# A change to a kernel

A Trainium2 kernel in raw Bass. Each change is traced through the code before it is run; then its result is given, and at the end why.

## The inputs

From the reference program:

~~~python
kernel_name = 'mk_perceiver_d1_seqx_r4_973fd2'
~~~

The reference program's inputs, by name, type and shape:

~~~text
x: float32 [16, 64, 512]
ctx_1024: float32 [16, 1601, 256]
L0_xattn_Wq: float32 [512, 512]
L0_xattn_bq: float32 [512]
L0_xattn_Wk: float32 [256, 512]
L0_xattn_bk: float32 [512]
L0_xattn_Wv: float32 [256, 512]
L0_xattn_bv: float32 [512]
L0_xattn_Wkv_dca: float32 [256, 1024]
L0_xattn_bkv_dca: float32 [1024]
L0_xattn_qn_w: float32 [32]
L0_xattn_qn_b: float32 [32]
L0_xattn_kn_w: float32 [32]
L0_xattn_kn_b: float32 [32]
L0_xattn_kn_dca_w: float32 [32]
L0_xattn_kn_dca_b: float32 [32]
L0_xattn_Wo: float32 [512, 512]
L0_xattn_bo: float32 [512]
L0_attn_Wq: float32 [512, 512]
L0_attn_Wk: float32 [512, 128]
L0_attn_Wv: float32 [512, 128]
L0_attn_Wo: float32 [512, 512]
L0_ffn_w_gate_router: float32 [8, 512]
L0_ffn_w_gate_proj: float32 [8, 192, 512]
L0_ffn_w_up_proj: float32 [8, 192, 512]
L0_ffn_w_down_proj: float32 [8, 512, 192]
~~~

## The kernel

This version passes the check below. Parts that the changes do not touch are left out, as marked.

~~~python
from contextlib import ExitStack
import concourse.bass as bass
from concourse import mybir
ALU = mybir.AluOpType
ACT = mybir.ActivationFunctionType
AX_X = mybir.AxisListType.X
F32 = mybir.dt.float32
F32R = mybir.dt.float32r
U32 = mybir.dt.uint32
I32 = mybir.dt.int32
P = 128
B, SQ, D = 16, 64, 512
SK, DC, DCA = 1601, 256, 16
H, HD = 16, 32
T = B * SQ
NT = T // P
KD = D // P
KC = DC // P
SM = SK - DCA
CH = -(-SM // P)
LAST = CH - 1
# ... lines 22 to 27 left out
E_, F = 8, 192
# ... lines 29 to 50 left out
        last = pe.transpose(bank[:, k * P:(k + 1) * P], src[:, k * P:(k + 1) * P], ident)
    return last
def product(pe, bank, lhs, rhs):
    n = rhs.shape[1]
    for k in range(n):
        last = pe.matmul(bank, lhs[:, k, :], rhs[:, k, :], start=(k == 0), stop=(k == n - 1))
    return last
# ... lines 58 to 62 left out
        last = pe.matmul(bank, lhs, rhs, start=(n == 0), stop=(n == len(todo) - 1))
    return last
def rsqrt_seed(nc, act, seed, log, v, eps, done, count):
    nc.scalar.activation(log, v, ACT.Ln, bias=eps).then_inc(done, 1)
# ... lines 67 to 78 left out
def load_context(sp, io, g, b, free=None):
# ... lines 80 to 85 left out
def prepare(nc, io, g, psum):
    with ExitStack() as ctx:
# ... lines 88 to 94 left out
        wq = sb("wq", [P, KD, D])
        yd = sb("yd", [P, KC, B * DCA])
        bq = sb("bq", [P, D])
        bkd = sb("bkd", [P, D])
# ... lines 99 to 118 left out
        norms = g.ctxT[0:1, 0, 1, 0:6 * HD].rearrange("p (n d) -> p n d", n=6)
        cross = g.ctxT[0:1, 0, 0, 0:8 * HD].rearrange("p (i n d) -> p i n d", i=2, n=4)
        peak = sb("peak", [1, 2, 4])
# ... lines 122 to 127 stand in the diff
            return i * 2 + (u + 1)
        with nc.Block() as block:
            @block.sync
            def _(sp):
                for n, (lo, hi) in enumerate(PARTS):
                    sp.dma_start(g.x[:, lo:hi, :], io["x"].rearrange("(t p) d -> p t d", p=P)[:, lo:hi, :]).then_inc(s[f"x{n}"], 16)
                    if n == 0:
                        sp.dma_start(wq[:], io["wq"].rearrange("(k p) n -> p k n", p=P)).then_inc(s["wq"], 16)
# ... lines 136 to 138 left out
                sp.dma_start(wk[:], io["wk"].rearrange("(k p) n -> p k n", p=P)).then_inc(s["wk"], 16)
# ... lines 140 to 145 stand in the diff
                sp.wait_ge(s["vd_out"], 32)
            @block.scalar
            def _(act):
# ... lines 149 to 158 stand in the diff
                for stage in ("xe", "qe", "qlog", "qseed"):
                    act.sem_inc(s[stage], 2)
# ... lines 161 to 164 left out
                def evac_xT(i, u):
                    act.wait_ge(s["trx"], done(i, u))
                    act.wait_ge(s["qp"], before(i, u))
                    nc.scalar.copy(xT[:, u], psum[:, u, :].rearrange("p (k t) -> p k t", k=KD)).then_inc(s["xe"], 1)
                def evac_heads(i, u, dst, w, b):
                    act.wait_ge(s["trq"], done(i, u))
                    nc.scalar.activation(dst, psum[:, 4 + u, :].rearrange("p (k t) -> p k t", k=GROUPS),
                                         ACT.Identity, scale=g.cols[:, w:w + 1], bias=g.cols[:, b:b + 1]).then_inc(s["qe"], 1)
                def evac_queries(i, u):
                    evac_heads(i, u, g.q[:, :, bass.ds((i * 2 + u) * P, P)], 0, 1)
                def seed(i, u):
                    act.wait_ge(s["qrd"], done(i, u))
                    act.wait_ge(s["qm"], before(i, u))
                    rsqrt_seed(nc, act, qseed[:, u], qlog[:, u], ss[:, u], g.cols[:, 8:9], s["qlog"],
# ... lines 179 to 184 stand in the diff
                seed(0, 1)
                def steps(i, more):
                    for u in range(2):
                        if more:
# ... lines 189 to 209 left out
            def _(pool):
                pool.sem_inc(s["qsq"], 2)
                def square(i, u):
                    pool.wait_ge(s["qb"], done(i, u))
# ... lines 214 to 225 left out
                pool.wait_ge(s["cols"], 16)
# ... lines 227 to 232 stand in the diff
                nc.gpsimd.tensor_copy(g.wv_hi[:], wv[:]).then_inc(s["wv_hi"], 1)
# ... lines 234 to 239 left out
                nc.gpsimd.tensor_tensor(g.wv_lo[:], wv[:], g.wv_hi[:].bitcast(F32), ALU.subtract).then_inc(s["wv_lo"], 1)
# ... lines 241 to 245 left out
            def _(dve):
# ... lines 247 to 253 left out
                def statistics(n):
                    lo, hi = PARTS[n]
                    dve.wait_ge(s[f"x{n}"], 16)
                    for t in range(lo, hi):
                        nc.vector.bn_stats(st[:, t, :], g.x[:, t, :]).then_inc(s["bs"], 1)
                    for t in range(lo, hi):
                        dve.wait_ge(s["bs"], t + 1)
                        nc.vector.bn_aggr(mv[:, t, :], st[:, t, :]).then_inc(s["ba"], 1)
                def x_rstd(n):
                    lo, hi = PARTS[n]
                    dve.wait_ge(s["rseed"], n + 1)
                    link(rsqrt_refine(nc, dve, rs[:, lo:hi], rtmp[:, lo:hi], mv[:, lo:hi, 1], LN_EPS, rseed[:, lo:hi],
                                      s["rn1"], s["rn2"], n + 1))
                def normalise_x(i, u):
                    t = i * 2 + u
                    dve.wait_ge(s["trx"], before(i, u))
                    nc.vector.tensor_scalar(xn[:, u], g.x[:, t, :], mv[:, t, 0:1], rs[:].unsqueeze(2)[:, t, :],
                                            ALU.subtract, ALU.mult).then_inc(s["xn"], 1)
                def center(w):
                    rows, n = w.shape[0], w.shape[1] // HD
                    sums = msum[:].rearrange("p k h -> p (k h)")[0:rows, 0:n]
                    link(nc.vector.tensor_reduce(sums, head_view(w), AX_X, ALU.add))
                    link(nc.vector.scalar_tensor_tensor(out=head_view(w), in0=spread(sums, HD), scalar=-1.0 / HD,
                                                        in1=head_view(w), op0=ALU.mult, op1=ALU.add))
# ... lines 278 to 295 stand in the diff
                        last = nc.vector.tensor_tensor(cross[:, n], norms[:, 2:6, :], norms[:, n:n + 1, :].to_broadcast([1, 4, HD]),
                                                       ALU.mult)
                    link(last)
                    link(nc.vector.tensor_tensor(cross, cross, cross, ALU.mult))
                    nc.vector.tensor_reduce(peak[:], cross, AX_X, ALU.max)
                    link(nc.vector.tensor_reduce(power[:], cross, AX_X, ALU.add))
                    link(nc.vector.tensor_scalar(power[:, 0, 0:4:2], peak[:, 0, 0:4:2], 1.25 * HD / 15, None, ALU.mult))
                    link(nc.vector.tensor_tensor(power[:, 0], power[:, 0], power[:, 1], ALU.add))
                    link(nc.vector.tensor_tensor(power[:, 0, 0:4:2], power[:, 0, 0:4:2], power[:, 0, 1:4:2], ALU.add))
# ... lines 305 to 311 stand in the diff
                    nc.vector.tensor_tensor(qc[:, u], psum[:, 2 + u, :], b, ALU.add).then_inc(s["qb"], 1)
# ... lines 313 to 316 left out
                def scale_heads(i, u):
# ... lines 318 to 322 left out
                    nc.vector.scalar_tensor_tensor(out=head_view(qn[:, u]), in0=head_view(qc[:, u]), scalar=HD ** 0.5,
                                                   in1=spread(qr[:, u], HD), op0=ALU.mult, op1=ALU.mult).then_inc(s["qm"], 1)
# ... lines 325 to 331 stand in the diff
                for u in range(2):
                    normalise_x(1, u)
                head_norm(0, bq[:])
# ... lines 335 to 340 left out
                dve.sem_inc(s["wkd_c"], 1)
                dve.wait_ge(s["bv"], 16)
                link(nc.vector.tensor_tensor(bvt[:], bvs[:, 0:KD], bvs[:, KD:2 * KD], ALU.add))
                nc.vector.tensor_copy(bvb[:], spread(bvt[:], P)).then_inc(s["bvb"], 1)
                head_norm(NT // 2 - 1, bq[:])
                dve.wait_ge(s["wk"], 16)
# ... lines 347 to 353 stand in the diff
            @block.tensor
            def _(pe):
                for stage in ("trx", "qp", "trq"):
                    pe.sem_inc(s[stage], 2)
# ... lines 358 to 362 left out
                def project(i, u):
                    pe.wait_ge(s["xe"], done(i, u))
                    pe.wait_ge(s["qb"], before(i, u))
                    product(pe, psum[:, 2 + u, :], xT[:, u], wq[:]).then_inc(s["qp"], 1)
# ... lines 367 to 370 left out
                def steps(i, heads, more):
                    for u in range(2):
                        project(i, u)
                        if more:
                            turn_x(i + 1, u)
                        if heads:
# ... lines 377 to 382 stand in the diff
                    steps(i, True, True)
                steps(NT // 2 - 1, True, False)
# ... lines 385 to 388 left out
                for u in range(2):
                    pe.wait_ge(s["qb"], before(i, u))
                    product(pe, psum[:, 2 + u, :], yd[:, :, u * P:(u + 1) * P], wkd[:]).then_inc(s["qp"], 1)
                    turn_heads(i - 1, u)
                for u in range(2):
                    product(pe, psum[:, 6 + u, :], yd[:, :, u * P:(u + 1) * P], wvd[:]).then_inc(s["vdp"], 1)
                pe.wait_ge(s["bvb"], 1)
                pe.wait_ge(s["wo"], 16)
# ... lines 397 to 401 left out
def score_maxima(nc, io, g, psum):
    K_BANK, TR_BANK, S_BANK, M_BANK = 0, 1, 2, 4
    ONE = 1
    with ExitStack() as ctx:
# ... lines 406 to 420 left out
        turned = sb("max_turned", [2 * PAIRS, P])
# ... lines 422 to 430 stand in the diff
                        chunk(b, c, P)
                    chunk(b, LAST, LM)
                    finish(b)
            eng.sem_inc(s["over"], ONE)
        def nothing(*_):
            pass
        with nc.Block() as block:
            @block.sync
            def _(sp):
                def chunk(b, c, w):
                    sp.wait_ge(s["krd"], step(b, c))
                    sp.sem_inc(s["gate_sp"], 1)
                    sp.dma_start(y[:, :, 0:w], io["y"][b].rearrange("(k p) t -> p k t", p=P)[:, :, bass.ds(c * P, w)])\
                        .then_inc(s["y"], 16)
                def finish(b):
                    sp.wait_ge(s["me"], b + 1)
                    sp.sem_inc(s["gate_sp"], 1)
                    sp.dma_start(io["shift"][b], turned[:]).then_inc(s["out"], 16)
# ... lines 449 to 455 stand in the diff
                    n = step(b, c)
# ... lines 457 to 466 left out
                def scores(w, keys):
# ... lines 468 to 471 left out
                    last.then_inc(s["sc"], 1)
                def start(b):
                    pe.wait_ge(s["q"], b * 4 + 4)
                    pe.sem_inc(s["gate"], 1)
                def finish(b):
                    pe.wait_ge(s["best"], (b + 1) * CH)
                    scores(DCA, g.kd[:, :, bass.ds(b * DCA, DCA)])
# ... lines 479 to 485 stand in the diff
                    n = step(b, c)
# ... lines 487 to 489 left out
                    nc.scalar.activation(kT[:, :, 0:w], psum[:, TR_BANK, :].rearrange("p (g t) -> p g t", g=GROUPS)[:, :, 0:w],
                                         ACT.Identity, scale=g.cols[:, 2:3], bias=g.cols[:, 3:4]).then_inc(s["ke"], 1)
                def finish(b):
# ... lines 493 to 499 stand in the diff
                    pool.sem_clear(sem)
                pool.wait_ge(s["over"], 4 * ONE)
            @block.vector
            def _(dve):
                links = s["link"]
                def start(b):
                    nc.vector.memset(queries[:], 0.0).then_inc(s["clear"], 1)
                    dve.wait_ge(s["clear"], b + 1)
                    for i in range(4):
                        rows, at = slice(i * HD, (i + 1) * HD), slice(i * SQ, (i + 1) * SQ)
                        nc.vector.tensor_copy(queries[rows, :, at], g.q[rows, :, bass.ds(b * SQ, SQ)]).then_inc(s["q"], 1)
                    nc.vector.memset(best[:, 0], MASKED).then_inc(s["fresh"], 1)
                def chunk(b, c, w):
# ... lines 513 to 525 left out
                    dve.wait_ge(s["sc"], b + n)
# ... lines 527 to 537 left out
                def finish(b):
                    dve.wait_ge(s["sc"], (b + 1) * (CH + 1))
                    reduce(best[:, 1], DCA).then_inc(s["second"], 1)
# ... lines 541 to 547 stand in the diff
        def sb(name, shape, dt=F32):
# ... lines 549 to 568 left out
        def buf(c):
            return 2 if c == LAST else c % 2
        def at(b, c):
            return (b, c) if c < CH else (b + 1, c - CH)
        def done(b, c):
# ... lines 574 to 593 stand in the diff
        with nc.Block() as block:
            @block.sync
            def _(sp):
# ... lines 597 to 601 left out
                def shifts(b):
                    if not isinstance(b, int):
                        sp.wait_ge(s["qb"], b * parts(True))
# ... lines 605 to 610 left out
                def batch(b, guarded):
# ... lines 612 to 614 left out
                    load_context(sp, io, g, b, free)
# ... lines 616 to 623 stand in the diff
                with sp.Else():
# ... lines 625 to 629 left out
            def _(act):
                act.preload_act_table_set(TABLES)
                for stage in ("ke", "ve", "ex", "klog", "kseed"):
                    act.sem_inc(s[stage], CH)
                act.sem_inc(s["yhi"], CH + EARLY)
                act.sem_inc(s["oe"], 1)
                def y_high(b, c):
                    b, c = at(b, c)
                    n = next(n for n, (lo, hi) in enumerate(LANDING) if lo <= c < hi)
                    w = min(P, SM - c * P)
# ... lines 640 to 645 stand in the diff
                    act.wait_ge(s["tr"], done(b, c))
                    act.wait_ge(s["klo"], before(b, c))
                    nc.scalar.activation(k32[:, buf(c), :, 0:w],
                                         psum[:, TR_BANK, :].rearrange("p (g t) -> p g t", g=GROUPS)[:, :, 0:w],
                                         ACT.Identity, scale=g.cols[:, 2:3], bias=g.cols[:, 3:4]).then_inc(s["ke"], 1)
                def v_evac(b, c):
# ... lines 652 to 655 left out
                    if c == LAST:
                        nc.scalar.copy(g.v_last[0:DCA_ROW, :, 0:PW - 1], bank[0:DCA_ROW]).then_inc(s["ve"], 1)
                    else:
                        nc.scalar.copy(g.v[:, buf(c), :, 0:PW - 1], bank).then_inc(s["ve"], 1)
# ... lines 660 to 665 left out
                def exps(b, c):
                    b, c = at(b, c)
                    act.wait_ge(s["sc"], done(b, c))
# ... lines 669 to 671 left out
                def o_evac(b):
                    act.wait_ge(s["pv"], done(b, LAST))
# ... lines 674 to 679 left out
                def ctx_evac(b):
                    act.wait_ge(s["ct"], b + 1)
# ... lines 682 to 687 stand in the diff
                    k_evac(0, 0)
                    v_evac(0, 1)
                    seed(0, 1)
# ... lines 691 to 696 stand in the diff
                            k_evac(b, c + 1)
                        if ahead(c, 2, room):
                            v_evac(b, c + 2)
                            seed(b, c + 2)
                        if c == LAST:
                            o_evac(b)
                        if ahead(c, 1, room):
# ... lines 704 to 710 stand in the diff
                pool.sem_inc(s["ksq"], CH)
                pool.sem_inc(s["ylo"], CH + EARLY)
                pool.sem_inc(s["on"], 1)
                def y_low(b, c):
# ... lines 715 to 718 left out
                    nc.gpsimd.tensor_tensor(g.y_lo[:, buf(c), :, 0:w], y[:, :, c * P:c * P + w],
                                            g.y_hi[:, buf(c), :, 0:w].bitcast(F32), ALU.subtract).then_inc(s["ylo"], 1)
                def square(b, c):
                    b, c = at(b, c)
                    pool.wait_ge(s["kb"], done(b, c))
                    pool.wait_ge(s["krd"], before(b, c))
                    nc.gpsimd.tensor_tensor(sq[:, buf(c)], kc[:, buf(c)], kc[:, buf(c)], ALU.mult).then_inc(s["ksq"], 1)
                def normalise(b):
                    pool.wait_ge(s["rc"], b + 1)
                    pool.wait_ge(s["ct"], b + 1)
                    for j in range(2):
                        rows = slice(j * SQ, (j + 1) * SQ)
                        for n, dst in enumerate((g.ctx, od)):
                            nc.gpsimd.tensor_tensor(dst[rows], o_sb[rows, :, n * PW + j * HD:n * PW + (j + 1) * HD],
                                                    rinv[rows, :, n:n + 1].to_broadcast([SQ, PAIRS, HD]),
                                                    ALU.mult).then_inc(s["onp"], 1)
                    pool.wait_ge(s["onp"], b * 4 + 4)
                    nc.gpsimd.tensor_tensor(g.ctx[:], g.ctx[:], od[:], ALU.add).then_inc(s["on"], 1)
                def first(guarded):
                    square(0, 0)
                    y_low(0, 2)
                    square(0, 1)
                def steps(b, room, guarded):
                    for c in range(CH):
                        if ahead(c, 3, room):
                            y_low(b, c + 3)
                        if ahead(c, 2, room):
# ... lines 746 to 752 stand in the diff
                    dve.sem_inc(s[stage], CH)
                def k_bias(b, c):
                    b, c = at(b, c)
                    dve.wait_ge(s["kp"], done(b, c))
                    dve.wait_ge(s["km"], before(b, c))
                    nc.vector.tensor_tensor(kc[:, buf(c)], psum[:, K_BANK, :], g.bk[:], ALU.add).then_inc(s["kb"], 1)
# ... lines 759 to 773 left out
                def k_split(b, c):
# ... lines 775 to 779 left out
                    dve.wait_ge(s["sc"], before(b, c))
# ... lines 781 to 792 stand in the diff
                    if guarded:
                        dve.wait_ge(s["shift"], b * 16 + 16)
                        nc.vector.tensor_copy(shift[:], shift_raw[:]).then_inc(s["qb"], 1)
                def second_keys(b):
                    dve.wait_ge(s["sc"], done(b, -1))
# ... lines 798 to 801 left out
                    nc.vector.tensor_tensor(lo, kd, hi.bitcast(F32), ALU.subtract).then_inc(s["kd"], 1)
                def first(guarded):
# ... lines 804 to 810 stand in the diff
                    k_bias(0, 1)
                    k_split(0, 0)
                    k_reduce(0, 1)
                    k_norm(0, 1)
# ... lines 815 to 821 stand in the diff
                            k_split(b, c + 1)
                        if ahead(c, 2, room):
# ... lines 824 to 827 left out
# ... lines 828 to 834 stand in the diff
                    pe.sem_inc(s[stage], CH)
                def project(b, c, bank, w_hi, w_lo, free, stage):
                    b, c = at(b, c)
# ... lines 838 to 854 left out
                def scores(b, c, guarded):
                    b, c = at(b, c)
                    pe.wait_ge(s["khi"], done(b, c))
                    pe.wait_ge(s["klo"], done(b, c))
                    pe.wait_ge(s["ex"], done(b, c - 1))
                    if c == 0:
                        pe.wait_ge(s["qb"], b * parts(guarded) + parts(guarded))
                    if c == 0 and guarded:
                        pe.wait_ge(s["selected"], 1)
                    if c == LAST:
                        pe.wait_ge(s["kd"], b * 2 + 2)
                    for n in range(GROUPS):
                        out = psum[:, S_BANK + n // 2, (n % 2) * 4 * SQ:(n % 2 + 1) * 4 * SQ]
# ... lines 868 to 870 left out
                    last.then_inc(s["sc"], 1)
                def weighted(b, c):
                    pe.wait_ge(s["ex"], done(b, c))
                    pe.wait_ge(s["ve"], done(b, c))
# ... lines 875 to 891 left out
                def first(guarded):
# ... lines 893 to 898 left out
                def steps(b, room, guarded):
                    for c in range(CH):
# ... lines 901 to 907 left out
                        if ahead(c, 1, room):
# ... lines 909 to 915 stand in the diff
        return sp.dma_start(g.raw[:, n, :].rearrange("p (k n) -> p k n", k=KD),
# ... lines 917 to 922 left out
def self_attention(nc, io, g, psum):
    VW = HD + 1
    OP, TR, QB, KB, SB, PB = 0, 1, 2, 3, 4, 6
    with ExitStack() as ctx:
# ... lines 927 to 929 left out
        wo, wq, wk, wv, wo2, mask = g.wo, g.sa_wq, g.sa_wk, g.sa_wv, g.sa_wo, g.mask
        cx = sb("cx", [P, 2, KD, P])
# ... lines 932 to 950 left out
        def done(i, u):
            return i * 2 + (u + 3)
        def before(i, u):
            return i * 2 + (u + 1)
        def rounds(eng, steps):
            with eng.Fori(0, NT // 2 - 1) as i:
                steps(i, True)
            steps(NT // 2 - 1, False)
        def last_one(i, u):
            return i * 2 + (u + 2)
        with nc.Block() as block:
# ... lines 962 to 967 left out
            def _(pool):
                nc.gpsimd.memset(vv[:], 0.0).then_inc(s["zero"], 1)
                nc.gpsimd.memset(kT[:], 0.0).then_inc(s["set"], 1)
                pool.wait_ge(s["zero"], 1)
                for b in range(2):
                    pool.wait_ge(s["set"], b + 1)
                    nc.gpsimd.memset(vv[b * SQ:(b + 1) * SQ, :, :, :, b, HD].rearrange("p u j v -> p (u j) v"), 1.0).then_inc(s["set"], 1)
                pool.wait_ge(s["set"], 3)
                for n, (hi, lo) in enumerate(g.experts[0]):
# ... lines 977 to 980 left out
                    nc.gpsimd.tensor_tensor(lo, g.raw[:, n, :], hi.bitcast(F32), ALU.subtract)
            @block.scalar
            def _(act):
# ... lines 984 to 990 stand in the diff
                                   g.ctxT[:, :, :, bass.ds((i * 2 + u) * P + SQ, P)]).then_inc(s["cx"], 1)
# ... lines 992 to 996 left out
                def x_evac(i, u):
# ... lines 998 to 1001 left out
                    nc.scalar.copy(xT[:, u, :, P:P + SQ], bank[:, :, 0:SQ]).then_inc(s["xe"], 1)
                def qv_evac(i, u):
# ... lines 1004 to 1009 left out
                    for b in range(2):
                        rows = slice(b * SQ, (b + 1) * SQ)
# ... lines 1012 to 1018 left out
                def p_evac(i, u, n):
                    act.wait_ge(s[f"pt{n}"], done(i, u))
                    act.wait_ge(s["pv"], before(i, u))
                    nc.scalar.copy(pT[:, u, 4 * n:4 * n + 4, :],
                                   psum[:, (QB, KB)[n], :].rearrange("p (h t) -> p h t", h=4)).then_inc(s[f"pe{n}"], 1)
                def o_evac(i, u):
                    act.wait_ge(s["trc"], done(i, u))
                    act.wait_ge(s["op2"], before(i, u))
                    nc.scalar.copy(cT[:, u], psum[:, TR, :].rearrange("p (k t) -> p k t", k=KD)).then_inc(s["cte"], 1)
                for u in range(2):
                    ctx_chunk(0, u)
                seed(0, 0)
# ... lines 1031 to 1036 stand in the diff
                    if more:
                        for u in range(2):
# ... lines 1039 to 1050 stand in the diff
                    o_evac(i, 1)
                    if more:
                        x_evac(i + 1, 0)
                        x_evac(i + 1, 1)
                rounds(act, steps)
            @block.vector
# ... lines 1057 to 1063 stand in the diff
                    nc.vector.tensor_tensor(t1[:, u], psum[:, OP, :], g.bo[:], ALU.add).then_inc(s["tp"], 1)
                    dve.wait_ge(s["tp"], done(i, u))
                    x = g.x[:, i * 2 + u, :]
                    nc.vector.tensor_tensor(x, x, t1[:, u], ALU.add).then_inc(s["x1"], 1)
                def stats(i, u):
                    dve.wait_ge(s["x1"], done(i, u))
                    dve.wait_ge(s["ba"], before(i, u))
                    dve.sem_inc(s["gate"], 1)
# ... lines 1072 to 1074 left out
                    dve.sem_inc(s["gate"], 1)
# ... lines 1076 to 1084 left out
                def keys(i, u):
# ... lines 1086 to 1088 left out
                    for n in range(KV):
                        rows = slice(n * HD, (n + 1) * HD)
# ... lines 1091 to 1117 left out
                def residual2(i, u):
                    dve.wait_ge(s["op2"], done(i, u))
                    x = g.x[:, i * 2 + u, :]
                    nc.vector.tensor_tensor(x, x, psum[:, (OP, PB)[u], :], ALU.add).then_inc(s["x2"], 1)
                def stats2(i, u):
                    dve.wait_ge(s["x2"], done(i, u))
                    dve.sem_inc(s["gate"], 1)
                    nc.vector.bn_stats(g.st[:, i * 2 + u, :], g.x[:, i * 2 + u, :])
                def first_half(i, u):
                    residual(i, u)
                    stats(i, u)
# ... lines 1129 to 1134 stand in the diff
                    for u in range(2):
                        softmax(i, u)
                    if more:
# ... lines 1138 to 1146 left out
                rounds(dve, steps)
            @block.tensor
# ... lines 1149 to 1161 stand in the diff
                        pe.wait_ge(s["xe"], last_one(i, u))
                    else:
                        pe.wait_ge(s["cte"], last_one(i, u))
                    transposes(pe, psum[:, TR, :], xn[:, u, :], g.ident[:]).then_inc(s["trx"], 1)
                def qkv(i, u):
                    pe.wait_ge(s["xe"], done(i, u))
                    if u:
                        pe.wait_ge(s["qe"], last_one(i, u))
                    else:
                        pe.wait_ge(s["pe0"], last_one(i, u))
# ... lines 1172 to 1189 left out
                def scores(i, u):
# ... lines 1191 to 1193 left out
                    for n in range(GROUPS):
                        for j in range(2):
                            rows = slice(j * SQ, (j + 1) * SQ)
# ... lines 1197 to 1199 left out
                def turn_probs(i, u):
                    pe.wait_ge(s["ex"], done(i, u))
                    for n in range(2):
                        if u:
                            pe.wait_ge(s[f"pe{n}"], last_one(i, u))
                        elif n == 0:
                            pe.wait_ge(s["qe"], done(i, 1))
                        else:
                            pe.wait_ge(s["ke"], done(i, 1))
                        transposes(pe, psum[:, (QB, KB)[n], :],
                                   pr[:, u, 8 * n:8 * n + 8, :].rearrange("p h t -> p (h t)"), g.ident[:]).then_inc(s[f"pt{n}"], 1)
                def weighted(i, u):
# ... lines 1212 to 1215 left out
                    for p in range(PAIRS):
                        if p % 4 == 0:
                            pe.wait_ge(s[f"pe{p // 4}"], done(i, u))
                        for j in range(2):
                            rows = slice(j * SQ, (j + 1) * SQ)
# ... lines 1221 to 1223 left out
                def turn_out(i, u):
                    pe.wait_ge(s["co"], done(i, u))
                    if u:
                        pe.wait_ge(s["cte"], last_one(i, u))
# ... lines 1228 to 1230 left out
                def out_product2(i, u, more):
# ... lines 1232 to 1234 left out
                    elif more:
                        pe.wait_ge(s["tp"], done(i + 1, 1))
# ... lines 1237 to 1245 stand in the diff
                    qkv(i, 0)
                    qkv(i, 1)
# ... lines 1248 to 1261 stand in the diff
                        turn_x(i + 1, 0)
                    out_product2(i, 1, more)
                    if more:
                        turn_x(i + 1, 1)
                rounds(pe, steps)
def experts(nc, io, g, psum):
    UP, TR, DN = 2, 4, 6
    with ExitStack() as ctx:
# ... lines 1270 to 1283 left out
        sc = sb("moe_sc", [P, NT, E_])
# ... lines 1285 to 1302 left out
        def chunk(i, v, t):
# ... lines 1304 to 1494 left out
def build(nc, io):
    with ExitStack() as ctx:
        psum = ctx.enter_context(nc.psum_tensor("psum", [P, 8, 512], F32))
# ... lines 1498 to 1503 stand in the diff
        g.ident = sb(ctx, "ident_sb", [P, P])
# ... lines 1505 to 1518 left out
                g.guard = sb(xa, "guard", [1, 1], I32)
# ... lines 1520 to 1527 left out
                g.qbd_hi = sb(xa, "qbd_hi", [P, GROUPS, 4 * SQ], F32R)
                g.qbd_lo = sb(xa, "qbd_lo", [P, GROUPS, 4 * SQ], F32R)
# ... lines 1530 to 1543 left out
def kernel(**inputs):
# ... lines 1545 to 1556 left out
    rows = np.arange(P)
# ... lines 1558 to 1587 left out
    io = {k[3:]: nc.dram_tensor(k, v.shape, F32, kind="ExternalInput").ap() for k, v in arrays.items()}
# ... lines 1589 to 1594 left out
~~~

## The check

Each version is built for the chip and then run in the instruction-level simulator with its race detector on. The run must end, and the outputs must be finite and agree with the reference within bounds. A version can fail by a data race, a semaphore race, a deadlock, NaN or inf, wrong values, a read of memory that it has not written, or a refusal by the build. The simulator fills memory that was never written with NaN and refuses most reads of bytes that still belong to an earlier tile. The race detector takes semaphore waits and drains, with what follows from them, as order. Queue order serves between TensorE's matmuls and transposes, except in the row-tile case below; on another engine it does not order a compute instruction's write after an earlier compute instruction's read, whatever the distance. It also counts as data races, when nothing orders them, two engines on one PSUM bank and 32-partition quadrant, reads included; two matmuls from different row tiles of one tiling mode into one bank and quadrant; and two Pool instructions in which different Q7 cores both read or both write the same 16 partitions, the cores being counted from each operand's start partition. A wait on an engine's compute instruction covers its earlier compute instructions. Most reads of SBUF or PSUM bytes last written under another tensor's name are refused, padding included.

## Change 1, to the kernel above

~~~diff
--- before.py
+++ after.py
@@ -122,6 +122,10 @@
         power = sb("power", [1, 2, 4])
         vd = xn
         PARTS = ((0, 2), (2, NT))
+        def read_guard(eng, name):
+            eng.wait_ge(s["guard"], 1)
+            eng.sem_inc(s["guard_read"], 1)
+            g.guards[name] = eng.value_load(g.guard[0:1, 0:1], min_val=0, max_val=1)
         def done(i, u):
             return i * 2 + (u + 3)
         def before(i, u):
@@ -140,6 +144,7 @@
                 sp.dma_start(wv[:], io["wv"].rearrange("(k p) n -> p k n", p=P)).then_inc(s["wv"], 16)
                 sp.dma_start(g.wo[:], io["wo"].rearrange("k p n -> p k n")).then_inc(s["wo"], 16)
                 load_context(sp, io, g, 0)
+                read_guard(sp, "sp")
                 for u in range(2):
                     sp.wait_ge(s["vd"], u + 1)
                     sp.dma_start(io["vd"][u * P:(u + 1) * P, :], vd[:, u, :]).then_inc(s["vd_out"], 16)
@@ -149,10 +154,10 @@
                 act.preload_act_table_set(TABLES)
                 act.dma_start(g.ident[:], io["ident"]).then_inc(s["ident"], 16)
                 act.dma_start(g.cols[:], io["cols"]).then_inc(s["cols"], 16)
+                act.dma_start(norms, io["norms"].rearrange("p (n d) -> p n d", n=6)).then_inc(s["norms"], 16)
                 act.dma_start(bq[:], io["bq"].partition_broadcast(P)).then_inc(s["bq"], 16)
                 act.dma_start(bkd[:], io["bkd"].partition_broadcast(P)).then_inc(s["bias"], 16)
                 act.dma_start(g.bk[:], io["bk"].partition_broadcast(P)).then_inc(s["bias"], 16)
-                act.dma_start(norms, io["norms"].rearrange("p (n d) -> p n d", n=6)).then_inc(s["norms"], 16)
                 act.dma_start(bvs[:], io["bv"]).then_inc(s["bv"], 16)
                 act.dma_start(g.bo[:], io["bo"].partition_broadcast(P)).then_inc(s["bo"], 16)
                 act.wait_ge(s["cols"], 16)
@@ -179,6 +184,7 @@
                                done(i, u)).then_inc(s["qseed"], 1)
                 evac_xT(0, 0)
                 evac_xT(0, 1)
+                read_guard(act, "act")
                 evac_xT(1, 0)
                 evac_xT(1, 1)
                 seed(0, 0)
@@ -227,6 +233,7 @@
                 for n, col in enumerate((PW - 1, 2 * PW - 1)):
                     nc.gpsimd.tensor_tensor(g.v_last[:, :, col], g.v_last[:, :, col],
                                             g.cols[:, 6 + n:7 + n].to_broadcast([P, PAIRS]), ALU.add)
+                read_guard(pool, "pool")
                 square(0, 0)
                 square(0, 1)
                 pool.wait_ge(s["wv"], 16)
@@ -278,18 +285,6 @@
                 def split(hi, lo, w):
                     link(nc.vector.tensor_copy(hi, w))
                     nc.vector.tensor_tensor(lo, w, hi.bitcast(F32), ALU.subtract)
-                statistics(0)
-                x_rstd(0)
-                for u in range(2):
-                    normalise_x(0, u)
-                dve.wait_ge(s["bq"], 16)
-                center(bq[:])
-                dve.wait_ge(s["bias"], 32)
-                center(bkd[:])
-                center(g.bk[:])
-                dve.wait_ge(s["wq"], 16)
-                center(wq[:].rearrange("p k n -> p (k n)"))
-                dve.sem_inc(s["wq_c"], 1)
                 def score_range():
                     dve.wait_ge(s["norms"], 16)
                     for n in range(2):
@@ -305,7 +300,21 @@
                     link(nc.vector.tensor_tensor(power[:, 0, 0:1], power[:, 0, 0:1], power[:, 0, 2:3], ALU.max))
                     link(nc.vector.tensor_scalar(power[:, 0, 0:1], power[:, 0, 0:1], SAFE_SCORE ** 2 / (SCALE ** 2 * HD * 15),
                                                  None, ALU.is_gt))
-                    nc.vector.tensor_copy(g.guard[:], power[:, 0, 0:1])
+                    nc.vector.tensor_copy(g.guard[:], power[:, 0, 0:1]).then_inc(s["guard"], 1)
+                statistics(0)
+                x_rstd(0)
+                for u in range(2):
+                    normalise_x(0, u)
+                score_range()
+                read_guard(dve, "dve")
+                dve.wait_ge(s["bq"], 16)
+                center(bq[:])
+                dve.wait_ge(s["bias"], 32)
+                center(bkd[:])
+                center(g.bk[:])
+                dve.wait_ge(s["wq"], 16)
+                center(wq[:].rearrange("p k n -> p (k n)"))
+                dve.sem_inc(s["wq_c"], 1)
                 def bias(i, u, b):
                     dve.wait_ge(s["qp"], done(i, u))
                     dve.wait_ge(s["qm"], before(i, u))
@@ -325,7 +334,9 @@
                 def head_norm(i, b):
                     for u in range(2):
                         bias(i, u, b)
+                    for u in range(2):
                         reduce(i, u)
+                    for u in range(2):
                         scale_heads(i, u)
                 statistics(1)
                 x_rstd(1)
@@ -347,7 +358,6 @@
                 center(wk[:].rearrange("p k n -> p (k n)"))
                 head_norm(NT // 2, bkd[:])
                 split(g.wk_hi[:], g.wk_lo[:], wk[:])
-                score_range()
                 dve.wait_ge(s["bop"], 1)
                 dve.wait_ge(s["bo"], 16)
                 nc.vector.tensor_tensor(g.bo[:], g.bo[:], psum[:, 0, :], ALU.add)
@@ -377,6 +387,7 @@
                             turn_heads(i - 1, u)
                 turn_x(0, 0)
                 turn_x(0, 1)
+                read_guard(pe, "pe")
                 pe.wait_ge(s["wq_c"], 1)
                 steps(0, False, True)
                 with pe.Fori(1, NT // 2 - 1) as i:
@@ -422,9 +433,8 @@
         queries = sb("max_q", [P, GROUPS, 4 * SQ])
         def step(b, c):
             return b * CH + (c + 1)
-        def rounds(eng, start, chunk, finish):
-            guard = eng.value_load(g.guard[0:1, 0:1], min_val=0, max_val=1)
-            with eng.If(guard != 0):
+        def rounds(eng, name, start, chunk, finish):
+            with eng.If(g.guards[name] != 0):
                 with eng.Fori(0, B) as b:
                     start(b)
                     with eng.Fori(0, LAST) as c:
@@ -449,7 +459,7 @@
                     sp.wait_ge(s["out"], b * 16 + 16)
                     sp.sem_inc(s["gate_sp"], 1)
                 sp.sem_inc(s["krd"], ONE)
-                rounds(sp, nothing, chunk, finish)
+                rounds(sp, "sp", nothing, chunk, finish)
             @block.tensor
             def _(pe):
                 def chunk(b, c, w):
@@ -479,7 +489,7 @@
                     pe.wait_ge(s["neg"], b + 1)
                     pe.transpose(psum[0:2 * PAIRS, M_BANK, 0:P], best[:].rearrange("p n q -> p (n q)"), g.ident[:])\
                         .then_inc(s["mt"], 1)
-                rounds(pe, start, chunk, finish)
+                rounds(pe, "pe", start, chunk, finish)
             @block.scalar
             def _(act):
                 def chunk(b, c, w):
@@ -493,7 +503,7 @@
                     act.wait_ge(s["mt"], b + 1)
                     nc.scalar.copy(turned[:], psum[0:2 * PAIRS, M_BANK, 0:P]).then_inc(s["me"], 1)
                 act.preload_act_table_set(TABLES)
-                rounds(act, nothing, chunk, finish)
+                rounds(act, "act", nothing, chunk, finish)
             @block.gpsimd
             def _(pool):
                 for sem in g.spent:
@@ -541,7 +551,7 @@
                     dve.wait_ge(s["second"], b + 1)
                     nc.vector.tensor_scalar(best[:], best[:], -1.0, None, ALU.mult).then_inc(s["neg"], 1)
                     dve.wait_ge(s["mt"], b + 1)
-                rounds(dve, start, chunk, finish)
+                rounds(dve, "dve", start, chunk, finish)
 def cross_attention(nc, io, g, psum):
     K_BANK, V_BANK, TR_BANK, S_BANK, O_BANK = 0, 1, 2, 3, 5
     with ExitStack() as ctx:
@@ -574,20 +584,20 @@
             return b * CH + (CH + c + 1)
         def before(b, c):
             return done(b, c - CH if c == LAST else c - 2 if c >= 2 else c - 3)
-        def batches(eng, first, steps):
+        def batches(eng, name, first, steps):
             def run(guarded):
                 first(guarded)
                 with eng.Fori(0, B - 1) as b:
                     steps(b, CH, guarded)
                 steps(B - 1, 0, guarded)
-            guard = eng.value_load(g.guard[0:1, 0:1], min_val=0, max_val=1)
-            with eng.If(guard != 0):
+            with eng.If(g.guards[name] != 0):
                 run(True)
             with eng.Else():
                 run(False)
             eng.sem_inc(s["over"], 1)
+        blocks = [(slice(i * HD, (i + 1) * HD), slice(i * SQ, (i + 1) * SQ)) for i in range(4)]
         def parts(guarded):
-            return 9 if guarded else 8
+            return 5 if guarded else 4
         def ahead(c, n, room):
             return c + n < CH + room
         o_bank = [psum[:, O_BANK + p // 3, (p % 3) * 2 * PW:(p % 3 + 1) * 2 * PW] for p in range(PAIRS)]
@@ -616,8 +626,7 @@
                     second_values(b)
                     if guarded:
                         shifts(b)
-                guard = sp.value_load(g.guard[0:1, 0:1], min_val=0, max_val=1)
-                with sp.If(guard != 0):
+                with sp.If(g.guards["sp"] != 0):
                     shifts(0)
                     with sp.Fori(1, B) as b:
                         batch(b, True)
@@ -640,6 +649,10 @@
                     act.wait_ge(g.landed[n], b * 16 + 16)
                     act.wait_ge(s["vp"], before(b, c))
                     nc.scalar.copy(g.y_hi[:, buf(c), :, 0:w], y[:, :, c * P:c * P + w]).then_inc(s["yhi"], 1)
+                def queries_high(b):
+                    act.wait_ge(s["sc"], done(b, -1))
+                    for rows, at in blocks:
+                        nc.scalar.copy(g.qbd_hi[rows, :, at], g.q[rows, :, bass.ds(b * SQ, SQ)]).then_inc(s["qhi"], 1)
                 def k_evac(b, c):
                     b, c = at(b, c)
                     w = DCA_ROW if c == LAST else P
@@ -682,6 +695,7 @@
                     nc.scalar.copy(g.ctxT[:, :, :, bass.ds(b * SQ, SQ)],
                                    psum[:, TR_BANK, 0:2 * P].rearrange("p (g j q) -> p g j q", g=2, j=2)).then_inc(s["ce"], 1)
                 def first(guarded):
+                    queries_high(0)
                     y_high(0, 2)
                     v_evac(0, 0)
                     seed(0, 0)
@@ -691,6 +705,8 @@
                     exps(0, 0)
                 def steps(b, room, guarded):
                     for c in range(CH):
+                        if c == LAST and room:
+                            queries_high(b + 1)
                         if ahead(c, 3, room):
                             y_high(b, c + 3)
                         if ahead(c, 1, room):
@@ -704,7 +720,7 @@
                             exps(b, c + 1)
                         if c == 2:
                             ctx_evac(b)
-                batches(act, first, steps)
+                batches(act, "act", first, steps)
                 ctx_evac(B)
             @block.gpsimd
             def _(pool):
@@ -746,7 +762,7 @@
                             square(b, c + 2)
                         if c == LAST:
                             normalise(b)
-                batches(pool, first, steps)
+                batches(pool, "pool", first, steps)
             @block.vector
             def _(dve):
                 for stage in ("kb", "krd", "kn1", "kn2", "krs", "km", "khi", "klo"):
@@ -781,12 +797,8 @@
                     nc.vector.tensor_copy(hi, src).then_inc(s["khi"], 1)
                     dve.wait_ge(s["khi"], done(b, c))
                     nc.vector.tensor_tensor(lo, src, hi.bitcast(F32), ALU.subtract).then_inc(s["klo"], 1)
-                def queries(b, guarded):
-                    dve.wait_ge(s["sc"], done(b, -1))
-                    blocks = [(slice(i * HD, (i + 1) * HD), slice(i * SQ, (i + 1) * SQ)) for i in range(4)]
-                    for rows, at in blocks:
-                        nc.vector.tensor_copy(g.qbd_hi[rows, :, at], g.q[rows, :, bass.ds(b * SQ, SQ)]).then_inc(s["qb"], 1)
-                    dve.wait_ge(s["qb"], b * parts(guarded) + 4)
+                def queries_low(b, guarded):
+                    dve.wait_ge(s["qhi"], b * 4 + 4)
                     for rows, at in blocks:
                         nc.vector.tensor_tensor(g.qbd_lo[rows, :, at], g.q[rows, :, bass.ds(b * SQ, SQ)],
                                                 g.qbd_hi[rows, :, at].bitcast(F32), ALU.subtract).then_inc(s["qb"], 1)
@@ -804,7 +816,7 @@
                     if guarded:
                         dve.wait_ge(s["select"], 16)
                         nc.vector.tensor_copy(select[:], select_raw[:]).then_inc(s["selected"], 1)
-                    queries(0, guarded)
+                    queries_low(0, guarded)
                     k_bias(0, 0)
                     k_reduce(0, 0)
                     k_norm(0, 0)
@@ -815,7 +827,7 @@
                 def steps(b, room, guarded):
                     for c in range(CH):
                         if c == LAST and room:
-                            queries(b + 1, guarded)
+                            queries_low(b + 1, guarded)
                         if ahead(c, 2, room):
                             k_bias(b, c + 2)
                         if ahead(c, 1, room):
@@ -828,7 +840,7 @@
                         if c == LAST:
                             dve.wait_ge(s["oe"], b + 2)
                             nc.vector.reciprocal(rinv[:], o_sb[:, :, PW - 1:2 * PW:PW]).then_inc(s["rc"], 1)
-                batches(dve, first, steps)
+                batches(dve, "dve", first, steps)
             @block.tensor
             def _(pe):
                 for stage in ("kp", "vp", "tr", "sc", "pv"):
@@ -909,7 +921,7 @@
                             scores(b, c + 1, guarded)
                         if c == 2:
                             turn_ctx(b)
-                batches(pe, first, steps)
+                batches(pe, "pe", first, steps)
                 turn_ctx(B)
 def load_experts(sp, io, g, e, n):
     if n < 2:
@@ -984,7 +996,6 @@
                 act.preload_act_table_set(TABLES)
                 for stage in ("cx", "xe", "qe", "ve", "ex", "pe0", "pe1", "cte", "rlog", "rseed"):
                     act.sem_inc(s[stage], 2)
-                act.wait_ge(s["set"], 3)
                 def ctx_chunk(i, u):
                     act.wait_ge(s["op"], before(i, u))
                     nc.scalar.copy(cx[:, u].rearrange("p (g j) t -> p g j t", g=2),
@@ -1031,6 +1042,7 @@
                 seed(0, 1)
                 x_evac(0, 0)
                 x_evac(0, 1)
+                act.wait_ge(s["set"], 3)
                 def steps(i, more):
                     for u in range(2):
                         qv_evac(i, u)
@@ -1039,12 +1051,11 @@
                             ctx_chunk(i + 1, u)
                     for u in range(2):
                         exps(i, u)
-                    for n in range(2):
-                        p_evac(i, 0, n)
+                    for u in range(2):
+                        for n in range(2):
+                            p_evac(i, u, n)
                     if more:
                         seed(i + 1, 0)
-                    for n in range(2):
-                        p_evac(i, 1, n)
                     o_evac(i, 0)
                     if more:
                         seed(i + 1, 1)
@@ -1057,7 +1068,6 @@
             def _(dve):
                 for stage in ("tp", "x1", "bs", "ba", "rn1", "rn2", "rs", "xn", "ke", "sm", "mx", "sb", "ri", "co", "x2"):
                     dve.sem_inc(s[stage], 2)
-                dve.wait_ge(s["set"], 3)
                 def residual(i, u):
                     dve.wait_ge(s["op"], done(i, u))
                     dve.wait_ge(s["x1"], before(i, u))
@@ -1129,6 +1139,7 @@
                     norm(i, u)
                 first_half(0, 0)
                 first_half(0, 1)
+                dve.wait_ge(s["set"], 3)
                 def steps(i, more):
                     for u in range(2):
                         keys(i, u)
@@ -1149,13 +1160,17 @@
             def _(pe):
                 for stage in ("op", "trx", "qp", "kp", "vp", "sp", "pt0", "pt1", "pv", "trc", "op2"):
                     pe.sem_inc(s[stage], 2)
-                def out_product(i, u):
-                    pe.wait_ge(s["cx"], done(i, u))
-                    if u:
-                        pe.wait_ge(s["tp"], done(i, 0))
-                    else:
-                        pe.wait_ge(s["ve"], last_one(i, 0))
-                    product(pe, psum[:, OP, :], cx[:, u], wo[:]).then_inc(s["op"], 1)
+                def out_product(i, u, half):
+                    if half == 0:
+                        pe.wait_ge(s["cx"], done(i, u))
+                        if u:
+                            pe.wait_ge(s["tp"], done(i, 0))
+                        else:
+                            pe.wait_ge(s["ve"], last_one(i, 0))
+                    for k in (2 * half, 2 * half + 1):
+                        last = pe.matmul(psum[:, OP, :], cx[:, u, k, :], wo[:, k, :], start=(k == 0), stop=(k == KD - 1))
+                    if half:
+                        last.then_inc(s["op"], 1)
                 def turn_x(i, u):
                     pe.wait_ge(s["xn"], done(i, u))
                     if u:
@@ -1237,9 +1252,9 @@
                     else:
                         pe.wait_ge(s["tp"], done(i, 1))
                     product(pe, psum[:, (OP, PB)[u], :], cT[:, u], wo2[:]).then_inc(s["op2"], 1)
-                pe.wait_ge(s["cx"], done(0, 0))
-                product(pe, psum[:, OP, :], cx[:, 0], wo[:]).then_inc(s["op"], 1)
-                out_product(0, 1)
+                for u in range(2):
+                    for half in range(2):
+                        out_product(0, u, half)
                 turn_x(0, 0)
                 turn_x(0, 1)
                 def steps(i, more):
@@ -1248,14 +1263,17 @@
                     scores(i, 0)
                     scores(i, 1)
                     if more:
-                        out_product(i + 1, 0)
+                        out_product(i + 1, 0, 0)
                     turn_probs(i, 0)
+                    if more:
+                        out_product(i + 1, 0, 1)
+                    turn_probs(i, 1)
                     weighted(i, 0)
-                    turn_probs(i, 1)
                     weighted(i, 1)
                     turn_out(i, 0)
                     if more:
-                        out_product(i + 1, 1)
+                        out_product(i + 1, 1, 0)
+                        out_product(i + 1, 1, 1)
                     turn_out(i, 1)
                     out_product2(i, 0, more)
                     if more:
@@ -1498,6 +1516,7 @@
         class Shared:
             pass
         g = Shared()
+        g.guards = {}
         def sb(stack, name, shape, dt=F32):
             return stack.enter_context(nc.sbuf_tensor(name, shape, dt))
         g.x = sb(ctx, "x_sb", [P, NT, D])
~~~

### Trace

1. The hunks in order.
 - prepare: `read_guard` waits on `s["guard"]` at 1, increments `guard_read`, and loads `g.guard` into `g.guards[name]`. It is called once each on sp, act, pool, dve and pe.
 - prepare, act: the `norms` DMA moves up the queue.
 - prepare, dve: `score_range` moves from the tail to after `normalise_x(0, u)`, and its final copy increments `guard`. `head_norm` splits into three loops.
 - score_maxima and cross_attention: `rounds` and `batches` take a name and branch on `g.guards[name]`.
 - cross_attention: `qbd_hi` is written by act (`queries_high`, new `qhi`), `qbd_lo` by dve. `parts` becomes 5 or 4.
 - self_attention: both `wait_ge(s["set"], 3)` move later, `p_evac` is regrouped, `out_product` is halved, and `turn_probs(i, 1)` goes before `weighted(i, 0)`.
 - build: `g.guards = {}`.

2. Who writes the guard before its reads? `nc.vector.tensor_copy(g.guard[:], power[:, 0, 0:1]).then_inc(s["guard"], 1)` is the only increment of `guard`, and each reader waits for 1. Dve waits too, so queue order is not relied on. `power` was produced under `link`. `guard_read` has no printed wait, so its five increments satisfy nothing by accident.

3. Can the guard waits form a cycle? The guard needs `x0`, rseed 1, `trx` 1 and 2 (met by PE's initial 2) and `norms`, which is issued on act's queue before act's first printed wait. PE stops only after `turn_x(0, 0)` and `turn_x(0, 1)`, which need the two `xn` that dve makes before `score_range`. Act stops after `evac_xT(0, 1)`, which needs those transposes. Sp has already issued its loads. Pool stops before `square(0, 0)`, and the guard chain names no product of that. Act's rseed lines are left out; their place ahead of `evac_xT` is not altered. No cycle appears.

4. Does the early `score_range` touch live bytes? `norms` and `cross` are disjoint slices of the first row of `g.ctxT`, and the next printed writer, `ctx_evac`, is in a later block. `power` and `peak` are prepare's own. The moved link steps are still before any loop, so they run once. Closed on the printed lines.

5. Are the loaded values valid in later blocks? Each engine loads outside its Fori, on its own name, and sp, pe, act and dve branch in both later functions, pool only in cross_attention. All five names are filled. `g.guard` is not rewritten. The calls of `rounds` and `batches` all carry names.

6. `head_norm`: biases 0 and 1, reductions 0 and 1, scales 0 and 1. Does waiting for bias 1 before reduction 0 stall? For i=0, `bias(0, 1)` needs `qp` 4. PE does `project(0, 0)`, `turn_x(1, 0)`, `project(0, 1)`; xn(1, 0) precedes `head_norm(0)`, and `qb` before is 2, already seeded. In a middle trip i=2, `project(2, 1)` follows `turn_heads(1, 0)`, needing the previous pair's `qm`. In the tail the same holds for the `yd` products. Then act's `seed(i, 0)` needs qrd(i, 0), which no longer waits for any scale. `qc`, `qn`, `qr`, `ss`, `qseed` are indexed by u. `bias(i, u)` still waits `qm` before(i, u), covering the old readers. No stall.

7. cross_attention numbers: SM=1585, CH=13, LAST=12. `queries_high(b)` waits `sc` at 13b+13, that is scores(b-1, 12); for b=0 the initial 13 meets it. At act's c=12 it asks for scores(b, 12), but act's c=11 already ran `exps(b, 12)`, which waits `s["sc"], done(b, c)` at the same value. So act does not block there. Dve at c=12 waits `qhi` 4(b+1)+4. Act's c=11 needs krd(b+1, 0) for its seed, which dve makes at c=11, earlier in its order. No cycle; for the last batch room is 0 and no extra call is made.

8. Dve lost its direct `sc` wait. Can `qbd_lo` or `shift` be overwritten under PE's reads? Act's copies follow its `sc` wait, and dve waits for all four copies, so the order follows transitively. PE reads `qbd_hi`, written by act, after waiting only `qb`; each counted `qb` increment of the lo parts follows dve's `qhi` wait, so that is ordered as well.

9. The counts: four lo increments plus, if guarded, one shift copy gives 5 or 4, equal to `parts`. Sp's `s["qb"], b * parts(True)` is 5 at b=1, reached only after the copy out of `shift_raw`, since increments come from dve in order with that copy last. Good.

10. Act's operands: 32 partitions at 0, 32, 64, 96, SBUF to SBUF, F32 to F32R output; act already writes `g.y_hi`, later `.bitcast(F32)`, the same way. The Trainium skill's ScalarE page lists a plain copy among its operations, and its table sets carry copy as filler. Hi plus lo reconstructs q whichever way hi rounds. `at` is shadowed only inside the function, where `done` alone is called.

11. The late `set` waits: does anything before them touch `vv` or `kT`? Ahead of act's wait come `ctx_chunk`, `seed` and `x_evac` (cx, seeds, xT); ahead of dve's, residual, stats and norm. `keys` and `qv_evac` come after. PE reaches `kT` and `vv` through `ke` and `ve`, so the pool memsets are ordered by transitivity.

12. `out_product` halves: matmuls k=0,1, then the transposes into banks 2 and 3, then k=2,3, all into bank 0. Can the transposes clear bank 0's written bits? The Trainium skill's PSUM page confines the clearing to the addressed bank, so the sum survives. `op` rises only with k=3. The first call now also waits `ve` 2, seeded by act. For i+1 the `ve` wait is 2i+4, V of (i, 1) evacuated.

13. `turn_probs(i, 1)` early: it waits `pe0`/`pe1` at 2i+3, exactly `p_evac(i, 0, n)`, which act issues after both exps. `p_evac(i, 1, n)` needs pt 2i+4 and pv 2i+2, the previous pair's. For i=0 that pv is the seeded 2; for i=3 nothing differs but `more`. `pT` and `pr` are indexed by u.

14. Does moving `seed(i+1, 0)` behind `p_evac(i, 1, ·)` close a loop? Dve's norm(i+1, 0) may wait for that seed, but `turn_probs(i, 1)` needs exps, whose softmaxes precede, and `p_evac(i, 0, n)`, which act issues before that seed. `op` of (i+1, 0) follows `turn_probs(i, 0)`, also free of dve's later work. `weighted`'s own bank waits are left out; transposes into banks 2 and 3 never supplied them.

15. Weighing: no printed line fails. The names `guard`, `guard_read` and `qhi` rest on left-out semaphore creation. The riskiest new access is PE's read of act-written `qbd_hi` through `qb`, closed by `dve.wait_ge(s["qhi"], b * 4 + 4)`. The forecast is a pass.

Verdict before the run: it passes the check (chance of passing: 80 in 100).

### Result

The version passed the check.

## Why change 1 passed

A near version failed with a data race:

~~~text
RaceCondition: Serialization hazard (Pool instruction with Q7 core 4 reading SBUF partitions 64-79 then Pool instruction with Q7 core 0 reading SBUF partitions 64-79): the earlier instruction is Pool instruction #31 and engine Pool is only synchronized with Pool instructions through #30 when the current instruction issues; two Q7 cores both reading, or both writing, the same 16 SBUF partitions at the same time can corrupt data and hang the Pool engine (seen on trn2 hardware). Make the Pool engine wait for the earlier instruction's completion before it issues the current one.
Earlier instruction:
[cut]
~~~

From that version to this one (the hunks that bear on the fault; 7 others are left out):

~~~diff
--- before.py
+++ after.py
@@ -733,9 +740,4 @@
                     pool.wait_ge(s["krd"], before(b, c))
                     nc.gpsimd.tensor_tensor(sq[:, buf(c)], kc[:, buf(c)], kc[:, buf(c)], ALU.mult).then_inc(s["ksq"], 1)
-                def queries(b, guarded):
-                    pool.wait_ge(s["qb"], b * parts(guarded) + 4)
-                    for rows, at in blocks[2:]:
-                        nc.gpsimd.tensor_tensor(g.qbd_lo[rows, :, at], g.q[rows, :, bass.ds(b * SQ, SQ)],
-                                                g.qbd_hi[rows, :, at].bitcast(F32), ALU.subtract).then_inc(s["qlo"], 1)
                 def normalise(b):
                     pool.wait_ge(s["rc"], b + 1)
@@ -751,5 +753,4 @@
                 def first(guarded):
                     square(0, 0)
-                    queries(0, guarded)
                     y_low(0, 2)
                     square(0, 1)
@@ -758,6 +759,4 @@
                         if ahead(c, 3, room):
                             y_low(b, c + 3)
-                        if c == LAST and room:
-                            queries(b + 1, guarded)
                         if ahead(c, 2, room):
                             square(b, c + 2)
@@ -799,10 +798,7 @@
                     dve.wait_ge(s["khi"], done(b, c))
                     nc.vector.tensor_tensor(lo, src, hi.bitcast(F32), ALU.subtract).then_inc(s["klo"], 1)
-                def queries(b, guarded):
-                    dve.wait_ge(s["sc"], done(b, -1))
+                def queries_low(b, guarded):
+                    dve.wait_ge(s["qhi"], b * 4 + 4)
                     for rows, at in blocks:
-                        nc.vector.tensor_copy(g.qbd_hi[rows, :, at], g.q[rows, :, bass.ds(b * SQ, SQ)]).then_inc(s["qb"], 1)
-                    dve.wait_ge(s["qb"], b * parts(guarded) + 4)
-                    for rows, at in blocks[:2]:
                         nc.vector.tensor_tensor(g.qbd_lo[rows, :, at], g.q[rows, :, bass.ds(b * SQ, SQ)],
                                                 g.qbd_hi[rows, :, at].bitcast(F32), ALU.subtract).then_inc(s["qb"], 1)
~~~

The delicate place is the hi/lo split of the queries. Here Act makes `qbd_hi`, and Vector subtracts over `for rows, at in blocks:` after `dve.wait_ge(s["qhi"], b * 4 + 4)`. That loop on `nc.vector.tensor_tensor` adds no Pool instruction. Both SBUF inputs use the same `rows`, so they start in one quadrant, as the Trainium skill's VectorE page asks.

The near version gave `blocks[2:]`, rows starting at 64 and 96, to Pool. In `first`, its `queries(0, guarded)` directly follows `square(0, 0)`. The deciding rule is in the message and the stated check: cores are counted from the operand's start, so core 4 of an instruction starting at 0 and core 0 of one starting at 64 both read 64-79. The new `pool.wait_ge(s["qb"], b * parts(guarded) + 4)` waits for Vector's copies, not for the preceding Pool instruction. The message does not name the operands; Pool instruction #31 is likely that square, and the later one the subtract on rows 64-95.

`normalise` still has Pool operands starting at 64. It first waits on `rc` and `ct`; Vector's `reciprocal` behind `rc` follows its work for that trip, partly left out, and this run raised no hazard there.

The trace in hindsight. The forecast was right. Steps 7 to 9 decided it: the `sc` value 13b+13, the `qhi` handoff and the 5 or 4 `qb` increments recount correctly. One clause of step 6 is false, without effect on the forecast: it says that qrd(i, 0) "no longer waits for any scale", but in the old single loop `reduce(i, 0)` already came before `scale_heads(i, 0)`, and in both orders it follows the scales of the pair before. It is `reduce(i, 1)` that used to stand behind `scale_heads(i, 0)` and no longer does. Step 4's "still before any loop" is unsupported in its "still": the old call of `score_range` stood at Vector's tail, after `head_norm(NT // 2, bkd[:])` and after left-out lines; that the moved steps run once is not affected. The trace never tested Pool instructions against each other by start partition, the risk that the near version met; its step 10 checked only Act's operands. Step 6 rests on a left-out seeding of `qb`, steps 3 and 14 on left-out seed and `weighted` lines, and step 15 on left-out semaphore creation; the pass settles these for the simulator. The chip was not run.

To carry over. When per-head row blocks are shared out among engines, check any block given to Pool by its start partition against the preceding Pool instructions: an operand at 64 puts core 0 where core 4 of an operand at 0 works, and a wait on Vector's increments need not cover the earlier Pool instruction.
